# A change to a kernel

A Trainium2 kernel in Tile for eight cores. Each change is traced through the code before it is run; then its result is given, and at the end why.

## The inputs

From the reference program:

~~~python
kernel_name = 'mk_sandwich_d1_jaxref_r8_e93ccf'
~~~

The reference program's inputs, by name, type and shape, before any split over the cores:

~~~text
L0_attn_hidden_states: bfloat16 [2, 2048, 128]
L0_attn_q_w: bfloat16 [128, 128]
L0_attn_q_b: bfloat16 [128]
L0_attn_k_w: bfloat16 [128, 128]
L0_attn_k_b: bfloat16 [128]
L0_attn_v_w: bfloat16 [128, 128]
L0_attn_v_b: bfloat16 [128]
L0_attn_o_w: bfloat16 [128, 128]
L0_attn_o_b: bfloat16 [128]
L0_ffn_Wqkv: bfloat16 [6, 128, 3072]
L0_ffn_q_scale: bfloat16 [6, 64]
L0_ffn_k_scale: bfloat16 [6, 64]
L0_ffn_Wo: bfloat16 [6, 1024, 128]
L0_ffn_ln_g: bfloat16 [6, 128]
L0_ffn_ln_b: bfloat16 [6, 128]
L0_ffn_W1: bfloat16 [6, 128, 682]
L0_ffn_b1: bfloat16 [6, 682]
L0_ffn_W2: bfloat16 [6, 341, 128]
L0_ffn_b2: bfloat16 [6, 128]
~~~

## The kernel

This version passes the check below.

~~~python
import numpy as np
import ml_dtypes
import concourse.bass as bass
from contextlib import ExitStack
from concourse import mybir
from concourse.ap import AP
F32 = mybir.dt.float32
BF = mybir.dt.bfloat16
AF = mybir.ActivationFunctionType
OP = mybir.AluOpType
AX = mybir.AxisListType
NT = 768
NA = 832
DEPTH = 6
SPACE = 17.0
SYNC = mybir.DependencyInfo(mybir.DependencyClass.Sync, mybir.DependencyReason.DATA)
NEG = -30000.0
def input_shard_spec():
    return {}
def _bf(a):
    return np.ascontiguousarray(a).astype(ml_dtypes.bfloat16)
def _rot_tables():
    half = np.arange(0, 64, 2, dtype=np.float64)
    inv_freq = 1.0 / 10000.0 ** (half / 64)
    base = (half + 0.4 * 64) / (1.4 * 64)
    def mat(pos, sign):
        fr = pos * inv_freq
        sc = base ** (sign * pos / 16.0)
        c = np.cos(fr) * sc
        s = np.sin(fr) * sc
        m = np.zeros((128, 128))
        for h in range(2):
            o = 64 * h
            for d in range(32):
                m[o + d, o + d] = c[d]
                m[o + d + 32, o + d + 32] = c[d]
                m[o + d + 32, o + d] = -s[d]
                m[o + d, o + d + 32] = s[d]
        return m
    tq = np.stack([mat(p, 1.0) for p in range(64)], axis=1)
    tk = np.stack([mat(p, -1.0) for p in range(-32, 64)], axis=1)
    return _bf(tq), _bf(tk)
def _consts():
    kk = np.arange(128)[:, None]
    r64 = np.arange(64)[None, :]
    mA = np.where((kk >= r64) & (kk <= r64 + 64), 0.0, NEG)
    kb = (np.arange(128) % 64)[:, None]
    r32 = np.arange(32)[None, :]
    mB = np.where((kb >= r32) & (kb <= r32 + 32), 0.0, NEG)
    maskA = np.tile(mA, (1, 8))
    maskB = np.tile(mB, (1, 16))
    ident = np.eye(128)
    onesm = np.full((128, 128), 1.0 / 128)
    hm = np.zeros((128, 16))
    for h in range(16):
        hm[8 * h : 8 * h + 8, h] = 1.0
    return _bf(np.concatenate([maskA, maskB, ident, onesm, hm], axis=1))
def _valids():
    v = np.ones((8, 128, 32), np.float32)
    for c in range(8):
        vl = 0.0 if c % 4 == 0 else 1.0
        vr = 0.0 if c % 4 == 3 else 1.0
        v[c, :, 0] = vl
        v[c, :, 1] = vr
        for m in range(12):
            for p in range(128):
                a = 64 * m + p
                v[c, p, 2 + m] = vl if a < 288 else (vr if a >= 800 else 1.0)
        for f in range(1, 12):
            for p in range(128):
                s = 64 * f - 32 + 32 * (p // 64) + (p % 64)
                v[c, p, 14 + f] = vl if s < 256 else 1.0
    return v
def kernel(tc, ins, outs):
    nc = tc.nc
    out = outs[0]
    tq_np, tk_np = _rot_tables()
    c_np = _consts()
    d_tq = nc.inline_tensor(tq_np, name="rot_q")
    d_tk = nc.inline_tensor(tk_np, name="rot_k")
    d_c = nc.inline_tensor(c_np, name="cst_bf")
    d_v = nc.inline_tensor(_valids(), name="cst_valid")
    d_id = nc.inline_tensor(np.eye(128).astype(np.float32), name="cst_idf")
    x_flat = ins["L0_attn_hidden_states"][:, :, :].flatten_outer_dims()
    pid = nc.partition_id()
    own = pid * 512
    left = ((pid + 7) % 8) * 512
    right = ((pid + 1) % 8) * 512
    with ExitStack() as es:
        cp = es.enter_context(tc.tile_pool(name="cst", bufs=1))
        lw = es.enter_context(tc.tile_pool(name="lw", bufs=2))
        wp = es.enter_context(tc.tile_pool(name="work", bufs=2))
        pq = es.enter_context(tc.tile_pool(name="psQ", bufs=2, space=bass.MemoryType.PSUM))
        pr = es.enter_context(tc.tile_pool(name="psR", bufs=2, space=bass.MemoryType.PSUM))
        po = es.enter_context(tc.tile_pool(name="psO", bufs=2, space=bass.MemoryType.PSUM))
        pm = es.enter_context(tc.tile_pool(name="psM", bufs=2, space=bass.MemoryType.PSUM))
        dp = es.enter_context(tc.tile_pool(name="dram", bufs=3, space=bass.MemoryType.DRAM))
        nc.scalar.preload_act_table_set("natural_log_exp_and_others")
        lwA = lw.tile([128, 3072], BF, tag="wqkv", name="lwA")
        hT = lwA[:, 0:NA]
        QT = lwA[:, NA : 2 * NA]
        KT = lwA[:, 2 * NA : 3 * NA]
        waT = lwA[:, 3 * NA : 3 * NA + 512].rearrange("p (a b) -> p a b", b=128)
        xa = lw.tile([128, 7, 128], BF, tag="wo", name="xa")
        xr = cp.tile([128, 6, 128], BF, name="xr")
        vt = cp.tile([128, 32], F32, name="vt")
        cb = cp.tile([128, 512 + 512 + 128 + 128 + 16], BF, name="cb")
        idf = cp.tile([128, 128], F32, name="idf")
        wa = wp.tile([128, 4, 128], BF, tag="ge", name="wa")
        vob = cp.tile([128, 2, 128], BF, name="vob")
        pr1 = cp.tile([32, 128], BF, name="pr1")
        pr2 = cp.tile([36, 128], BF, name="pr2")
        qkb = cp.tile([128, 2, DEPTH, 64], BF, name="qkb")
        tq = cp.tile([128, 64, 128], BF, name="tq")
        tk = cp.tile([128, 96, 128], BF, name="tk")
        chunks = [(0, 128), (128, 128), (256, 85), (341, 128), (469, 128), (597, 85)]
        nc.gpsimd.memset(pr2[:], 0.0)
        nc.sync.dma_start(out=xa[:, 0:2, :], in_=x_flat[bass.ds(left + 224, 256), :].rearrange("(i p) d -> p i d", p=128))
        nc.sync.dma_start(out=xa[0:32, 2, :], in_=x_flat[bass.ds(left + 480, 32), :])
        nc.sync.dma_start(out=xa[32:128, 2, :], in_=x_flat[bass.ds(own, 96), :])
        nc.sync.dma_start(out=xa[:, 3:6, :], in_=x_flat[bass.ds(own + 96, 384), :].rearrange("(i p) d -> p i d", p=128))
        nc.sync.dma_start(out=xa[0:32, 6, :], in_=x_flat[bass.ds(own + 480, 32), :])
        nc.sync.dma_start(out=xa[32:64, 6, :], in_=x_flat[bass.ds(right, 32), :])
        nc.scalar.dma_start(out=cb[:], in_=d_c[:, :])
        for i, k in enumerate(("q_w", "k_w", "v_w", "o_w")):
            nc.scalar.dma_start(out=wa[:, i, :], in_=ins["L0_attn_" + k][:, :])
        nc.scalar.dma_start(out=vt[:], in_=d_v[bass.ds(pid, 1), :, :].rearrange("o p f -> (o p) f"))
        r = 30
        for k in ("q_b", "k_b"):
            nc.gpsimd.dma_start(out=pr1[r : r + 1, :], in_=ins["L0_attn_" + k][:].unsqueeze(0))
            r += 1
        for i, k in enumerate(("v_b", "o_b")):
            nc.gpsimd.dma_start(out=vob[:, i, :], in_=ins["L0_attn_" + k][:].unsqueeze(0).broadcast_to([128, 128]))
        r = 0
        for k in ("ln_g", "ln_b", "b2"):
            nc.sync.dma_start(out=pr1[r : r + 6, :], in_=ins["L0_ffn_" + k][:, :])
            r += 6
        for k in ("q_scale", "k_scale"):
            for h in range(2):
                nc.sync.dma_start(out=pr1[r : r + 6, 64 * h : 64 * h + 64], in_=ins["L0_ffn_" + k][:, :])
            r += 6
        nc.sync.dma_start(out=xr[:, 0:2, :], in_=x_flat[bass.ds(left + 256, 256), :].rearrange("(i p) d -> p i d", p=128))
        nc.sync.dma_start(out=xr[:, 2:6, :], in_=x_flat[bass.ds(own, 512), :].rearrange("(i p) d -> p i d", p=128))
        nc.sync.dma_start(out=idf[:], in_=d_id[:, :])
        for i, k in enumerate(("q_scale", "k_scale")):
            nc.sync.dma_start(
                out=qkb[:, i, :, :].rearrange("p l d -> p (l d)"),
                in_=ins["L0_ffn_" + k][:, :].rearrange("l d -> (l d)").unsqueeze(0).broadcast_to([128, 384]),
            )
        for i, (c0, cn) in enumerate(chunks):
            nc.sync.dma_start(out=pr2[6 * i : 6 * i + 6, 0:cn], in_=ins["L0_ffn_b1"][:, c0 : c0 + cn])
        maskA = cb[:, 0:512]
        maskB = cb[:, 512:1024]
        ident = cb[:, 1024:1152]
        onesm = cb[:, 1152:1280]
        hm = cb[:, 1280:1296]
        wqkv, wo, w1, w2 = [], [], [], []
        def load_weights(l):
            eng = nc.gpsimd if l else nc.sync
            t = lw.tile([128, 3072], BF, tag="wqkv", name=f"wqkv{l}")
            eng.dma_start(out=t[:], in_=ins["L0_ffn_Wqkv"][l, :, :])
            wqkv.append(t)
            t = lw.tile([128, 8, 128], BF, tag="wo", name=f"wo{l}")
            eng.dma_start(out=t[:], in_=ins["L0_ffn_Wo"][l, :, :].rearrange("(c p) o -> p c o", p=128))
            wo.append(t)
            t = lw.tile([128, 682], BF, tag="w1", name=f"w1{l}")
            eng.dma_start(out=t[:], in_=ins["L0_ffn_W1"][l, :, :])
            w1.append(t)
            t = lw.tile([128, 3, 128], BF, tag="w2", name=f"w2{l}")
            eng.dma_start(out=t[:, 0:2, :], in_=ins["L0_ffn_W2"][l, 0:256, :].rearrange("(c p) o -> p c o", p=128))
            eng.dma_start(out=t[0:85, 2, :], in_=ins["L0_ffn_W2"][l, 256:341, :])
            w2.append(t)
        eps5 = cp.tile([128, 1], F32, name="eps5")
        nc.vector.memset(eps5[:], 1e-5)
        mvA = wp.tile([128, 7, 2], F32, name="mvA", bufs=1)
        rsA = wp.tile([128, 7], F32, name="rsA", bufs=1)
        nc.vector.memset(mvA[:], 1.0)
        for i in range(7):
            n = 128 if i < 6 else 64
            st = wp.tile([128, 6], F32, tag="bst", name="bst", bufs=4)
            nc.vector.bn_stats(st[0:n], xa[0:n, i, :])
            nc.vector.bn_aggr(mvA[0:n, i, :], st[0:n])
        nc.scalar.activation(rsA[:], mvA[:, :, 1], AF.Ln, bias=eps5[:, 0:1])
        nc.scalar.activation(rsA[:], rsA[:], AF.Exp, scale=-0.5)
        for i in range(7):
            n = 128 if i < 6 else 64
            h = wp.tile([128, 128], BF, tag="onA", name="h")
            nc.vector.tensor_scalar(h[0:n, :], xa[0:n, i, :], mvA[0:n, i, 0:1], rsA[0:n, i : i + 1], OP.subtract, OP.mult)
            tp = pq.tile([128, 1024], BF, tag="q", name="tp")
            nc.tensor.transpose(tp[:, 0:n], h[0:n, :], ident[0:n, 0:n])
            nc.scalar.copy(hT[:, 128 * i : 128 * i + n], tp[:, 0:n])
        tpw = pr.tile([128, 1024], BF, tag="r", name="tpw")
        for i in range(4):
            nc.tensor.transpose(tpw[:, 128 * i : 128 * i + 128], wa[:, i, :], ident)
        nc.vector.tensor_copy(lwA[:, 3 * NA : 3 * NA + 512], tpw[:, 0:512])
        pr1x = cp.tile([32, 128], BF, name="pr1x")
        nc.vector.tensor_copy(pr1x[:], pr1[:])
        tp1 = pm.tile([128, 1024], BF, tag="m", name="tp1")
        nc.tensor.transpose(tp1[:, 0:32], pr1x[:], ident[0:32, 0:32])
        par1 = cp.tile([128, 32], F32, name="par1")
        nc.vector.tensor_copy(par1[:], tp1[:, 0:32])
        for j in range(2):
            sl = slice(416 * j, 416 * j + 416)
            pj = pr.tile([128, 512], F32, tag="r", name="pj")
            nc.tensor.matmul(pj[:, 0:416], waT[:, 0, :], hT[:, sl])
            nc.vector.tensor_scalar(QT[:, sl], pj[:, 0:416], par1[:, 30:31], 1.0 / np.sqrt(8.0), OP.add, OP.mult)
            pk = po.tile([128, 512], F32, tag="o", name="pk")
            nc.tensor.matmul(pk[:, 0:416], waT[:, 1, :], hT[:, sl])
            nc.scalar.activation(KT[:, sl], pk[:, 0:416], AF.Identity, bias=par1[:, 31:32])
        nc.vector.tensor_scalar(KT[:, 0:288], KT[:, 0:288], vt[:, 0:1], None, OP.mult)
        nc.vector.tensor_scalar(KT[:, 800:832], KT[:, 800:832], vt[:, 1:2], None, OP.mult)
        nc.gpsimd.tensor_copy(tk[:, 0, 0:1], hT[:, 0:1])
        nc.gpsimd.tensor_copy(tq[:, 0, 0:1], hT[:, 0:1])
        load_weights(0)
        nc.sync.dma_start(out=tk[:], in_=d_tk[:, :, :])
        nc.sync.dma_start(out=tq[:], in_=d_tq[:, :, :])
        def late_params():
            pr2x = wp.tile([36, 128], BF, tag="onA", name="pr2x")
            nc.vector.tensor_copy(pr2x[:], pr2[:])
            nc.tensor.transpose(tp1[:, 64:100], pr2x[:], ident[0:36, 0:36])
            nc.vector.tensor_copy(par2[:], tp1[:, 64:100])
            nc.vector.tensor_copy(lnb_bf[:], par1[:, 6:12])
            nc.vector.tensor_tensor(qk_t[:], par1[:, 18:30], par1[:, 18:30], OP.mult)
            nc.vector.tensor_scalar(qk_t[:], qk_t[:], 1e-12, 2e-6, OP.is_lt, OP.mult)
            nc.vector.tensor_tensor(qk_fix[:], par1[:, 18:30], qk_t[:], OP.add)
            nc.vector.tensor_tensor(qk_t[:], qk_fix[:], qk_fix[:], OP.mult)
            nc.vector.reciprocal(iqk2[:], qk_t[:])
            nc.gpsimd.memset(wss[:], 0.0)
            for i in range(4):
                for h in range(2):
                    nc.gpsimd.tensor_copy(wss[64 * h : 64 * h + 64, :, i, 4 * h + i], iqk2[64 * h : 64 * h + 64, 6 * (i // 2) : 6 * (i // 2) + 6])
            qkt = wp.tile([128, 768], BF, tag="ge", name="qkt")
            qkf = qkb[:].rearrange("p a l d -> p (a l d)")
            nc.gpsimd.tensor_tensor(qkt[:], qkf, qkf, OP.mult)
            nc.gpsimd.tensor_scalar(qkt[:], qkt[:], 1e-12, 2e-6, OP.is_lt, OP.mult)
            nc.gpsimd.tensor_tensor(qkf, qkf, qkt[:], OP.add)
        par2 = cp.tile([128, 36], F32, name="par2")
        lnb_bf = cp.tile([128, 6], BF, name="lnb_bf")
        qk_fix = cp.tile([128, 12], F32, name="qk_fix")
        qk_t = cp.tile([128, 12], F32, name="qk_t")
        iqk2 = cp.tile([128, 12], F32, name="iqk2")
        wss = cp.tile([128, DEPTH, 4, 32], BF, name="wss")
        def ln_tok(src, dst, n):
            st = wp.tile([128, 6], F32, tag="bst", name="bst", bufs=4)
            mv = wp.tile([128, 2], F32, tag="bmv", name="bmv", bufs=4)
            nc.vector.bn_stats(st[0:n], src)
            nc.vector.bn_aggr(mv[0:n], st[0:n])
            rs = wp.tile([128, 1], F32, tag="rs", name="rs", bufs=4)
            nc.scalar.activation(rs[0:n], mv[0:n, 1:2], AF.Ln, bias=eps5[0:n, 0:1])
            nc.scalar.activation(rs[0:n], rs[0:n], AF.Exp, scale=-0.5)
            nc.vector.tensor_scalar(dst, src, mv[0:n, 0:1], rs[0:n, 0:1], OP.subtract, OP.mult)
        x1 = cp.tile([128, 6, 128], F32, name="x1")
        zT = cp.tile([128, NT], F32, name="zT")
        xsA = cp.tile([128, NT + 1], BF, name="xs0")
        nc.gpsimd.memset(xsA[64:128, 0:1], 0.0)
        def skew(dst, src, a, b):
            nc.gpsimd.tensor_copy(dst[0:64, a:b], src[0:64, a:b])
            nc.gpsimd.tensor_copy(dst[64:128, a + 1 : b + 1], src[64:128, a:b])
            if a < 256 <= b:
                nc.vector.tensor_scalar(dst[64:128, 256:257], dst[64:128, 256:257], vt[64:128, 0:1], None, OP.mult)
        def tile_a(t):
            oA = po.tile([128, 16, 9], F32, tag="o", name="oA")
            for u in range(2):
                m = 2 * t + u
                QX = wp.tile([128, 16, 64], BF, tag="on", name="QX")
                (nc.vector if u else nc.gpsimd).tensor_tensor(
                    QX[:],
                    QT[:, 32 + 64 * m : 96 + 64 * m].unsqueeze(1).broadcast_to([128, 16, 64]),
                    hm.unsqueeze(2).broadcast_to([128, 16, 64]),
                    OP.mult,
                )
                pv = pq.tile([128, 512], F32, tag="q", name="pv")
                nc.tensor.matmul(pv[:, 0:128], hT[:, 64 * m : 64 * m + 128], waT[:, 2, :])
                va = wp.tile([128, 16, 9], BF, tag="va", name="va", bufs=3)
                nc.gpsimd.memset(va[:, :, 8:9], 1.0)
                nc.vector.tensor_tensor(
                    va[:, :, 0:8], pv[:, 0:128].rearrange("p (h d) -> p h d", d=8), vob[:, 0, :].rearrange("p (h d) -> p h d", d=8), OP.add
                )
                if m < 5 or m == 11:
                    nc.vector.tensor_scalar(va[:, :, 0:8], va[:, :, 0:8], vt[:, 2 + m : 3 + m], None, OP.mult)
                yield 0.7
                pT = wp.tile([128, 16, 64], BF, tag="pT", name="pTa", bufs=4)
                for k in range(2):
                    s = pr.tile([128, 512], F32, tag="r", name="s")
                    nc.tensor.matmul(s[:], ident, maskA, start=True, stop=False)
                    nc.tensor.matmul(
                        s[:], KT[:, 64 * m : 64 * m + 128], QX[:, 8 * k : 8 * k + 8, :].rearrange("p h q -> p (h q)"), start=False, stop=True
                    )
                    nc.scalar.activation(pT[:, 8 * k : 8 * k + 8, :].rearrange("p h q -> p (h q)"), s[:], AF.Exp)
                yield 1.3
                for h in range(16):
                    nc.tensor.matmul(oA[64 * u : 64 * u + 64, h, :], pT[:, h, :], va[:, h, :], start=(h == 0), stop=(h == 15), skip_group_check=True)
                yield 0.5
            rd = wp.tile([128, 16], F32, tag="rdA", name="rdA")
            nc.vector.reciprocal(rd[:], oA[:, :, 8])
            on = wp.tile([128, 16, 8], BF, tag="onA", name="onA")
            nc.vector.tensor_tensor(on[:], oA[:, :, 0:8], rd[:].unsqueeze(2).broadcast_to([128, 16, 8]), OP.mult)
            yield 1.0
            tp = pm.tile([128, 1024], BF, tag="m", name="tp")
            nc.tensor.transpose(tp[:, 0:128], on[:].rearrange("p h d -> p (h d)"), ident)
            aT = wp.tile([128, 128], BF, tag="aT", name="aT")
            nc.scalar.copy(aT[:], tp[:, 0:128])
            yield 0.7
            py = pm.tile([128, 512], F32, tag="m", name="py")
            nc.tensor.matmul(py[:, 0:128], aT[:], waT[:, 3, :])
            yo = wp.tile([128, 128], F32, tag="yo", name="yo")
            nc.vector.tensor_tensor(yo[:], py[:, 0:128], vob[:, 1, :], OP.add)
            yield 0.7
            yn = wp.tile([128, 128], F32, tag="yn", name="yn")
            ln_tok(yo[:], yn[:], 128)
            nc.vector.tensor_tensor(x1[:, t, :], yn[:], xr[:, t, :], OP.add)
            yield 2.2
            z = wp.tile([128, 128], F32, tag="yo", name="z")
            ln_tok(x1[:, t, :], z[:], 128)
            yield 2.0
            pz = pm.tile([128, 512], F32, tag="m", name="pz")
            nc.tensor.transpose(pz[:, 0:128], z[:], idf[:])
            nc.vector.tensor_copy(zT[:, 128 * t : 128 * t + 128], pz[:, 0:128])
            skew(xsA, zT, 128 * t, 128 * t + 128)
            yield 1.5
        x = zT
        layers = [dict() for _ in range(DEPTH + 1)]
        layers[0]["xs"] = xsA
        starts = [1, 1, 2, 2, 3, 3]
        def layer_prep(l):
            f0 = starts[l]
            for i in (1, 0):
                wv = wqkv[l][:, 1024 * i : 1024 * i + 1024].rearrange("p (h d) -> p h d", d=64)
                nc.gpsimd.tensor_tensor(wv, wv, qkb[:, i, l, :].unsqueeze(1).broadcast_to([128, 16, 64]), OP.mult)
            pb = pm.tile([128, 512], F32, tag="m", name="pb")
            for i, (c0, cn) in enumerate(chunks):
                nc.tensor.matmul(pb[0:cn, i : i + 1], w1[l][:, c0 : c0 + cn], lnb_bf[:, l : l + 1], start=True, stop=True, skip_group_check=True)
            b1e = wp.tile([128, 6], F32, tag="b1e", name="b1e")
            p2v = par2[:].rearrange("p (c l) -> p c l", l=6)
            for cs, cn in ((slice(0, 2), 128), (slice(3, 5), 128), (slice(2, 3), 85), (slice(5, 6), 85)):
                nc.vector.tensor_tensor(b1e[0:cn, cs], pb[0:cn, cs], p2v[0:cn, cs, l], OP.add)
            layers[l]["wqkf"] = wqkv[l]
            layers[l]["b1e"] = b1e
        def layer_tiles(l):
            f0 = starts[l]
            xsF = wp.tile([128, NT + 1], BF, tag="xsF", name="xsF")
            nc.gpsimd.memset(xsF[64:128, 64 * f0 : 64 * f0 + 1], 0.0)
            layers[l]["xsF"] = xsF
            if l < DEPTH - 1:
                xsN = wp.tile([128, NT + 1], BF, tag="xsA", name="xsA")
                nc.gpsimd.memset(xsN[:, 0 : 64 * f0], 0.0)
                nc.gpsimd.memset(xsN[64:128, 64 * f0 : 64 * f0 + 1], 0.0)
                layers[l + 1]["xs"] = xsN
        def block(l, bi, fa, fb):
            if bi == 0:
                layer_tiles(l)
            L = layers[l]
            xsA, xsF, wqkf, b1e = L["xs"], L["xsF"], L["wqkf"], L["b1e"]
            F = fb - fa
            n = 64 * F
            a = 64 * fa
            nk = n + 32
            J = (F + 1) // 2
            u = F / 4.0
            qkx = wp.tile([128, 16, 288], BF, tag="qkx", name="qkx")
            sqs = {}
            for c in (8, 9, 10, 11, 12, 13, 14, 15, 4, 5, 6, 7, 0, 1, 2, 3):
                p = pq.tile([128, 512], F32, tag="q", name="pqk")
                nc.tensor.matmul(p[:, 0:nk], wqkf[:, 128 * c : 128 * c + 128], xsA[:, a - 32 : a + n])
                nc.scalar.copy(qkx[:, c, 0:nk], p[:, 0:nk])
                if c % 4 == 3:
                    i = c // 4
                    sq = wp.tile([128, 4, 288], BF, tag="sq", name="sq", bufs=3)
                    sqs[i] = sq
                    eng = nc.gpsimd if i in (2, 1) else nc.vector
                    eng.tensor_tensor(sq[:, :, 0:nk], qkx[:, 4 * i : 4 * i + 4, 0:nk], qkx[:, 4 * i : 4 * i + 4, 0:nk], OP.mult)
                yield 0.35 * u
            yield 2.0 * u
            ss = pq.tile([128, 512], F32, tag="q", name="ss")
            for k, i in enumerate((2, 3, 1, 0)):
                for g in range(4):
                    nc.tensor.matmul(
                        ss[32 * g : 32 * g + 32, 0:nk], wss[:, l, i, :], sqs[i][:, g, 0:nk], start=(k == 0), stop=(k == 3), tile_position=(0, 32 * g)
                    )
            lns = wp.tile([128, 288], F32, tag="lns", name="lns")
            nc.vector.tensor_scalar(lns[:, 0:nk], ss[:, 0:nk], 1e-24, None, OP.max)
            nc.scalar.activation(lns[:, 0:nk], lns[:, 0:nk], AF.Ln)
            rin = wp.tile([128, 288], BF, tag="rin", name="rin")
            nc.scalar.activation(rin[:, 0:nk], lns[:, 0:nk], AF.Exp, scale=-0.5)
            rd_d = dp.tile([2, 4, 4, 288], BF, tag="rd_d", name="rd_d")
            for g in range(4):
                nc.sync.dma_start(out=rd_d[:, :, g, 0:nk].rearrange("h i n -> (h i) n"), in_=rin[32 * g : 32 * g + 8, 0:nk])
            rb = wp.tile([128, 16, 288], BF, tag="rb", name="rb")
            for i in (1, 0):
                for h in range(2):
                    src = rd_d[h : h + 1, 2 * i : 2 * i + 2, :, 0:nk].rearrange("h i g n -> h (i g) n").broadcast_to([64, 8, nk])
                    nc.sync.dma_start(out=rb[64 * h : 64 * h + 64, 8 * i : 8 * i + 8, 0:nk], in_=src)
            yield 2.0
            v1, v0 = [], []
            if bi == 0:
                vx = wp.tile([32, 16, 65], BF, tag="vx", name="vx", bufs=1)
                for k in range(2):
                    p = pq.tile([128, 512], F32, tag="q", name="pv0")
                    nc.tensor.matmul(p[0:32, :], xsA[:, a - 32 : a], wqkv[l][:, 2048 + 512 * k : 2560 + 512 * k])
                    nc.scalar.activation(vx[:, 8 * k : 8 * k + 8, 0:64], p[0:32].rearrange("p (h d) -> p h d", d=64), AF.Copy, scale=vt[0:32, 0:1])
                nc.vector.tensor_scalar(vx[:, :, 64:65], vt[0:32, 0:1].unsqueeze(1).broadcast_to([32, 16, 1]), 1e-30, None, OP.max)
                prev = vx[:, :, :]
            else:
                prev = L["vprev"]
            for j in range(J):
                tn = min(128, n - 128 * j)
                v = wp.tile([128, 16, 65], BF, tag="v1", name="v1", bufs=5)
                for k in range(2):
                    p = pq.tile([128, 512], F32, tag="q", name="pvv")
                    nc.tensor.matmul(p[0:tn, :], xsA[:, a + 128 * j : a + 128 * j + tn], wqkv[l][:, 2048 + 512 * k : 2560 + 512 * k])
                    pv3 = p[0:tn].rearrange("p (h d) -> p h d", d=64)
                    if fa < 4:
                        nc.scalar.activation(v[0:tn, 8 * k : 8 * k + 8, 0:64], pv3, AF.Copy, scale=vt[0:tn, 0:1])
                    else:
                        nc.scalar.copy(v[0:tn, 8 * k : 8 * k + 8, 0:64], pv3)
                if fa < 4:
                    nc.vector.tensor_scalar(v[0:tn, :, 64:65], vt[0:tn, 0:1].unsqueeze(1).broadcast_to([tn, 16, 1]), 1e-30, None, OP.max)
                else:
                    nc.gpsimd.memset(v[0:tn, :, 64:65], 1.0)
                w = wp.tile([128, 16, 65], BF, tag="v0", name="v0", bufs=4)
                nc.gpsimd.dma_start(out=w[0:32], in_=prev)
                nc.gpsimd.dma_start(out=w[32:tn], in_=v[0 : tn - 32])
                prev = v[tn - 32 : tn, :, :]
                v1.append(v)
                v0.append(w)
                yield 1.2
            L["vprev"] = prev
            yield 2.0
            qo = wp.tile([128, 8, F, 64], BF, tag="qo", name="qo")
            ko = wp.tile([128, 8, F, 96], BF, tag="ko", name="ko")
            per = min(512 // (8 * F), 16)
            for tab, cbase, pos0, cnt, dst in ((tk, 8, -32, 96, ko), (tq, 0, 0, 64, qo)):
                for r0 in range(0, cnt, per):
                    kk = min(per, cnt - r0)
                    p = pr.tile([128, 512], F32, tag="r", name="prot")
                    for r in range(kk):
                        pos = 32 + pos0 + r0 + r
                        nc.tensor.matmul(
                            p[:, 8 * F * r : 8 * F * r + 8 * F].rearrange("p (c f) -> p c f", f=F),
                            tab[:, r0 + r, :],
                            qkx[:, cbase : cbase + 8, pos : pos + 64 * (F - 1) + 1 : 64],
                            start=(r == 0),
                            stop=True,
                            skip_group_check=True,
                        )
                    rv = rb[:, cbase : cbase + 8, 32 + pos0 + r0 : 32 + pos0 + r0 + kk]
                    rv = AP(rv.tensor, rv.offset, [rv.ap[0], rv.ap[1], (64, F), rv.ap[2]])
                    nc.vector.tensor_tensor(
                        dst[:, :, :, r0 : r0 + kk], p[:, 0 : 8 * F * kk].rearrange("p (r c f) -> p c f r", c=8, f=F), rv, OP.mult
                    )
                    yield 0.6 * kk * F / 64.0
            pts = []
            for j in range(J):
                sp = [pr.tile([128, 512], F32, tag="r", name=f"s{e}") for e in range(2)]
                for e in range(2):
                    nc.tensor.matmul(sp[e][:], ident, maskB, start=True, stop=False, skip_group_check=True)
                for c in range(8):
                    for par in range(2):
                        for fi in range(min(2, F - 2 * j)):
                            for e in range(2):
                                nc.tensor.matmul(
                                    sp[e][64 * fi : 64 * fi + 64, 256 * par + 32 * c : 256 * par + 32 * c + 32],
                                    ko[64 * e : 64 * e + 64, c, 2 * j + fi, 32 * par : 32 * par + 64],
                                    qo[64 * e : 64 * e + 64, c, 2 * j + fi, 32 * par : 32 * par + 32],
                                    start=False,
                                    stop=True,
                                    skip_group_check=True,
                                )
                pT = wp.tile([128, 2, 512], BF, tag="pT", name="pT", bufs=4)
                for e in range(2):
                    nc.scalar.activation(pT[:, e, :], sp[e][:], AF.Exp, scale=8.0)
                pts.append(pT)
                yield 1.5
            oT = wp.tile([128, 8, 2, 2, 64], BF, tag="oT", name="oT", bufs=1)
            for fi in range(min(2, F)):
                Jf = (F - fi + 1) // 2
                np_ = 64 * Jf
                on = wp.tile([128, 16, 64], BF, tag="on", name="on")
                for h0, hn in ((0, 7), (7, 7), (14, 2)):
                    o = po.tile([128, 512], F32, tag="o", name="o")
                    ov = o[:, 0 : 65 * hn].rearrange("p (h d) -> p h d", d=65)
                    for hh in range(hn):
                        h = h0 + hh
                        for j in range(Jf):
                            for par in range(2):
                                r = 32 * (2 * j + par)
                                nc.tensor.matmul(
                                    ov[r : r + 32, hh, :],
                                    pts[j][64 * fi : 64 * fi + 64, h % 2, 256 * par + 32 * (h // 2) : 256 * par + 32 * (h // 2) + 32],
                                    (v1 if par else v0)[j][64 * fi : 64 * fi + 64, h, :],
                                    start=(hh == 0),
                                    stop=True,
                                    skip_group_check=True,
                                )
                    rd = wp.tile([128, 8], F32, tag="rd", name="rd", bufs=4)
                    nc.vector.reciprocal(rd[0:np_, 0:hn], ov[0:np_, :, 64])
                    nc.vector.tensor_tensor(
                        on[0:np_, h0 : h0 + hn, :], ov[0:np_, :, 0:64], rd[0:np_, 0:hn].unsqueeze(2).broadcast_to([np_, hn, 64]), OP.mult
                    )
                    yield 0.7
                tp = pm.tile([128, 1024], BF, tag="m", name="tp")
                for c in range(8):
                    nc.tensor.transpose(
                        tp[:, 128 * c : 128 * c + np_], on[0:np_, 2 * c : 2 * c + 2, :].rearrange("p h d -> p (h d)"), ident[0:np_, 0:np_]
                    )
                nc.scalar.copy(
                    oT[:, :, 0:Jf, fi, :],
                    tp[:].rearrange("p (c t) -> p c t", c=8)[:, :, 0:np_].rearrange("p c (j r) -> p c j r", r=64),
                )
                yield 1.0
            py = pm.tile([128, 512], F32, tag="m", name="py")
            for c in range(8):
                nc.tensor.matmul(py[:, 0:n], wo[l][:, c, :], oT[:, c, :, :, :].rearrange("p j f r -> p (j f r)")[:, 0:n], start=(c == 0), stop=(c == 7))
            nc.vector.tensor_tensor(x[:, a : a + n], py[:, 0:n], x[:, a : a + n], OP.add)
            skew(xsF, x, a, a + n)
            yield 2.5
            pmu = pm.tile([128, 512], F32, tag="m", name="pmu")
            nc.tensor.matmul(pmu[:, 0:n], onesm, xsF[:, a : a + n])
            xc = wp.tile([128, 256], BF, tag="xc", name="xc")
            nc.vector.tensor_tensor(xc[:, 0:n], xsF[:, a : a + n], pmu[:, 0:n], OP.subtract)
            x2 = wp.tile([128, 256], BF, tag="x2", name="x2")
            nc.gpsimd.tensor_tensor(x2[:, 0:n], xc[:, 0:n], xc[:, 0:n], OP.mult)
            yield 1.5
            nc.tensor.matmul(pmu[:, 256 : 256 + n], onesm, x2[:, 0:n])
            lv = wp.tile([128, 256], F32, tag="lv", name="lv")
            nc.scalar.activation(lv[:, 0:n], pmu[:, 256 : 256 + n], AF.Ln, bias=eps5[:, 0:1])
            rsd = wp.tile([128, 256], BF, tag="rsd", name="rsd")
            nc.scalar.activation(rsd[:, 0:n], lv[:, 0:n], AF.Exp, scale=-0.5)
            xn = wp.tile([128, 256], BF, tag="xn", name="xn")
            nc.vector.scalar_tensor_tensor(xn[:, 0:n], xc[:, 0:n], par1[:, l : l + 1], rsd[:, 0:n], OP.mult, OP.mult)
            yield 1.5
            hs = wp.tile([128, 3, 256], BF, tag="hs", name="hs")
            pg = po.tile([128, 512], F32, tag="o", name="pg")
            p3 = po.tile([128, 512], F32, tag="o", name="p3")
            pgv = [pg[:, 0:n], pg[:, 256 : 256 + n], p3[:, 0:n]]
            mm = None
            for i in range(3):
                cn = chunks[i][1]
                mm = nc.tensor.matmul(pgv[i][0:cn], w1[l][:, chunks[3 + i][0] : chunks[3 + i][0] + cn], xn[:, 0:n], start=True, stop=True)
            ge = wp.tile([128, 3, 256], BF, tag="ge", name="ge")
            gl = []
            for i in range(3):
                cn = chunks[i][1]
                gl.append(nc.scalar.activation(ge[0:cn, i, 0:n], pgv[i][0:cn], AF.Gelu, bias=b1e[0:cn, 3 + i : 4 + i]))
            for i in range(2):
                tc.add_manual_dep(gl[i].ins, mm.ins.name, SYNC, reason="gelu run")
            with tc.issue_after(gl[2].ins):
                nc.scalar.preload_act_table_set("natural_log_exp_and_others")
            nc.tensor.matmul(p3[0:85, 256 : 256 + n], w1[l][:, 256:341], xn[:, 0:n], start=True, stop=True)
            pa = po.tile([128, 512], F32, tag="o", name="pa")
            pav = [pa[:, 0:n], pa[:, 256 : 256 + n], p3[:, 256 : 256 + n]]
            for i in range(2):
                nc.tensor.matmul(pav[i], w1[l][:, chunks[i][0] : chunks[i][0] + 128], xn[:, 0:n], start=True, stop=True)
            for i in (2, 0, 1):
                cn = chunks[i][1]
                nc.vector.scalar_tensor_tensor(hs[0:cn, i, 0:n], pav[i][0:cn], b1e[0:cn, i : i + 1], ge[0:cn, i, 0:n], OP.add, OP.mult)
            yield 3.0
            p2 = pm.tile([128, 512], F32, tag="m", name="p2")
            for i in range(3):
                cn = chunks[i][1]
                nc.tensor.matmul(p2[:, 0:n], w2[l][0:cn, i, :], hs[0:cn, i, 0:n], start=(i == 0), stop=(i == 2))
            nc.vector.scalar_tensor_tensor(x[:, a : a + n], p2[:, 0:n], par1[:, 12 + l : 13 + l], x[:, a : a + n], OP.add, OP.add)
            if l < DEPTH - 1:
                skew(layers[l + 1]["xs"], x, a, a + n)
            yield 1.0
        mine = cp.tile([128, 4, 128], BF, name="mine")
        def final(t):
            pz = pm.tile([128, 512], F32, tag="m", name="pz")
            nc.tensor.transpose(pz[:, 0:128], x[:, 256 + 128 * t : 384 + 128 * t], idf[:])
            zf = wp.tile([128, 128], F32, tag="yo", name="zf")
            nc.vector.tensor_copy(zf[:], pz[:, 0:128])
            yield 0.5
            zn = wp.tile([128, 128], F32, tag="yn", name="zn")
            ln_tok(zf[:], zn[:], 128)
            nc.vector.tensor_tensor(mine[:, t, :], zn[:], x1[:, 2 + t, :], OP.add)
            yield 1.0
        def prep(l):
            if l == 0:
                late_params()
            else:
                load_weights(l)
            layer_prep(l)
            yield 0.1
        tasks = []
        for t in range(6):
            tasks.append((("A", t), [], 5.0, tile_a, (t,)))
            if t == 0:
                tasks.append((("prep", 0), [], 0.0, prep, (0,)))
            if t % 2 == 1:
                bi = t // 2
                fa, fb = ((1, 4), (4, 8), (8, 12))[bi]
                tasks.append((("B", 0, bi), [("A", t - 1), ("A", t), ("prep", 0)], 0.0, block, (0, bi, fa, fb)))
        for l in range(1, DEPTH):
            fr = [(starts[l], 4), (4, 8), (8, 12)]
            for bi, (fa, fb) in enumerate(fr):
                deps = [("B", l - 1, bi), ("prep", l)] + ([("B", l - 1, bi - 1)] if bi else [])
                tasks.append((("B", l, bi), deps, SPACE * max(0.5, (fb - fa) / 4.0), block, (l, bi, fa, fb)))
        out_tasks = []
        for tk_ in tasks:
            out_tasks.append(tk_)
            if tk_[0][0] == "B" and tk_[0][2] == 2 and tk_[0][1] < DEPTH - 1:
                l = tk_[0][1]
                pre = [("B", l - 1, 2)] if l else [("A", 5)]
                out_tasks.append((("prep", l + 1), pre, 0.0, prep, (l + 1,)))
        for t in range(4):
            out_tasks.append((("F", t), [("B", DEPTH - 1, 1 + t // 2)], 0.0, final, (t,)))
        done_at = {}
        live = []
        ready_t = 0.0
        nxt = 0
        while nxt < len(out_tasks) or live:
            cand = None
            if nxt < len(out_tasks):
                key, deps, space, fn, args = out_tasks[nxt]
                if all(d in done_at for d in deps):
                    cand = max([ready_t] + [done_at[d] for d in deps])
            tl = min((z[0] for z in live), default=None)
            if cand is not None and (tl is None or cand <= tl):
                live.append([cand, nxt, fn(*args), key])
                ready_t = cand + space
                nxt += 1
                continue
            it = min(live, key=lambda z: (z[0], z[1]))
            try:
                it[0] += next(it[2])
            except StopIteration:
                live.remove(it)
                done_at[it[3]] = it[0]
        every = wp.tile([128, 8, 512], BF, tag="rb", name="every")
        with tc.collective(replica_groups=[list(range(8))], shared_outs=[every[:]], sems=1) as cc:
            (recv,) = cc.sems
            cc.remote_dma_broadcast_einops(every[:], mine[:].rearrange("p t d -> p (t d)"), remote_sem=recv, repeat="R p f -> S p R f")
            cc.wait_inc(recv, 16, acquire=[every[:]])
        nc.sync.dma_start(
            out=out[:, :, :].flatten_outer_dims().rearrange("(r t p) d -> p r t d", t=4, p=128),
            in_=every[:].rearrange("p r (t d) -> p r t d", d=128),
        )
~~~

## The check

Each version is built for the chip and then run in the instruction-level simulator with its race detector on. The run must end, and the outputs must be finite and agree with the reference within bounds. A version can fail by a data race, a semaphore race, a deadlock, NaN or inf, wrong values, a read of memory that it has not written, or a refusal by the build. The simulator fills memory that was never written with NaN and refuses most reads of bytes that still belong to an earlier tile. Tile gives a tile its slot at its first write; tiles of one tag take their slots in the order in which the code first writes them, while other ready work may be reordered; a deadlock over slots is found when the kernel is built.

## Change 1, to the kernel above

~~~diff
--- before.py
+++ after.py
@@ -93,7 +93,19 @@
         pq = es.enter_context(tc.tile_pool(name="psQ", bufs=2, space=bass.MemoryType.PSUM))
         pr = es.enter_context(tc.tile_pool(name="psR", bufs=2, space=bass.MemoryType.PSUM))
         po = es.enter_context(tc.tile_pool(name="psO", bufs=2, space=bass.MemoryType.PSUM))
-        pm = es.enter_context(tc.tile_pool(name="psM", bufs=2, space=bass.MemoryType.PSUM))
+        pm = es.enter_context(tc.tile_pool(name="psM", bufs=1, space=bass.MemoryType.PSUM))
+        pw = es.enter_context(tc.tile_pool(name="psW", bufs=1, space=bass.MemoryType.PSUM))
+        keep = pw.tile([128, 512], F32, name="keep")
+        def warm(src, times=1):
+            n = int(np.prod(src.shape[1:]))
+            with tc.high_priority(offset=-60):
+                for _ in range(times):
+                    o = keep[:, 0:n]
+                    if len(src.shape) == 3:
+                        o = o.rearrange("p (a b) -> p a b", b=src.shape[2])
+                    if len(src.shape) == 4:
+                        o = o.rearrange("p (a b c) -> p a b c", b=src.shape[2], c=src.shape[3])
+                    nc.tensor.matmul(o, cb[:, 1024:1152], src, start=True, stop=True, skip_group_check=True)
         dp = es.enter_context(tc.tile_pool(name="dram", bufs=3, space=bass.MemoryType.DRAM))
         nc.scalar.preload_act_table_set("natural_log_exp_and_others")
         lwA = lw.tile([128, 3072], BF, tag="wqkv", name="lwA")
@@ -189,6 +201,7 @@
             tp = pq.tile([128, 1024], BF, tag="q", name="tp")
             nc.tensor.transpose(tp[:, 0:n], h[0:n, :], ident[0:n, 0:n])
             nc.scalar.copy(hT[:, 128 * i : 128 * i + n], tp[:, 0:n])
+            warm(hT[:, 0 : 128 * i + n] if i < 4 else hT[:, 128 * i + n - 512 : 128 * i + n], 2)
         tpw = pr.tile([128, 1024], BF, tag="r", name="tpw")
         for i in range(4):
             nc.tensor.transpose(tpw[:, 128 * i : 128 * i + 128], wa[:, i, :], ident)
@@ -287,6 +300,7 @@
                         s[:], KT[:, 64 * m : 64 * m + 128], QX[:, 8 * k : 8 * k + 8, :].rearrange("p h q -> p (h q)"), start=False, stop=True
                     )
                     nc.scalar.activation(pT[:, 8 * k : 8 * k + 8, :].rearrange("p h q -> p (h q)"), s[:], AF.Exp)
+                    warm(pT[:, 8 * k : 8 * k + 8, :])
                 yield 1.3
                 for h in range(16):
                     nc.tensor.matmul(oA[64 * u : 64 * u + 64, h, :], pT[:, h, :], va[:, h, :], start=(h == 0), stop=(h == 15), skip_group_check=True)
@@ -363,6 +377,8 @@
                 p = pq.tile([128, 512], F32, tag="q", name="pqk")
                 nc.tensor.matmul(p[:, 0:nk], wqkf[:, 128 * c : 128 * c + 128], xsA[:, a - 32 : a + n])
                 nc.scalar.copy(qkx[:, c, 0:nk], p[:, 0:nk])
+                if c % 2:
+                    warm(qkx[:, c, 0:nk])
                 if c % 4 == 3:
                     i = c // 4
                     sq = wp.tile([128, 4, 288], BF, tag="sq", name="sq", bufs=3)
@@ -448,6 +464,7 @@
                     nc.vector.tensor_tensor(
                         dst[:, :, :, r0 : r0 + kk], p[:, 0 : 8 * F * kk].rearrange("p (r c f) -> p c f r", c=8, f=F), rv, OP.mult
                     )
+                    warm(dst[:, :, :, r0 : r0 + kk])
                     yield 0.6 * kk * F / 64.0
             pts = []
             for j in range(J):
@@ -469,6 +486,8 @@
                 pT = wp.tile([128, 2, 512], BF, tag="pT", name="pT", bufs=4)
                 for e in range(2):
                     nc.scalar.activation(pT[:, e, :], sp[e][:], AF.Exp, scale=8.0)
+                warm(pT[:, 0, :])
+                warm(pT[:, 1, :])
                 pts.append(pT)
                 yield 1.5
             oT = wp.tile([128, 8, 2, 2, 64], BF, tag="oT", name="oT", bufs=1)
~~~

### Trace

1. The diff, in order.
   - Hunk 1: pool `psM` goes from `bufs=2` to `bufs=1`. A new pool `psW` holds `keep` `[128, 512]` F32, and `warm` issues matmuls of `cb[:, 1024:1152]` with a given `src` into `keep`.
   - Hunk 2: `warm(..., 2)` on `hT` slices.
   - Hunk 3: `warm(pT[:, 8*k:8*k+8, :])` in `tile_a`.
   - Hunk 4: `warm(qkx[:, c, 0:nk])` for odd `c`.
   - Hunk 5: `warm(dst[:, :, :, r0:r0+kk])` after each rotation group.
   - Hunk 6: `warm(pT[:, 0, :])` and `warm(pT[:, 1, :])`.

2. PSUM space. Banks are psQ 2, psR 2, psO 2, psM 1 and psW 1, which is 8. A `[128, 512]` F32 tile is 2 KiB, and a `[128, 1024]` BF tile is also 2 KiB. The Trainium skill's PSUM page gives 8 banks of 2 KiB per partition, so the count fits exactly.

3. Are the `warm` operands legal and written?
   - `cb` is written by one DMA before the loop, and `ident` is already read from the same bytes.
   - `hT`: for i=0 the slice is 0:128, for i=3 it is 0:512, for i=4 it is 128:640, and for i=6 (n=64) it is 320:832. All were copied by trip i, and n is at most 512.
   - `pT` in `tile_a`: 8*64 = 512 columns, written by the Exp just above.
   - `qkx`: nk is at most 288.
   - `dst` for F=4: 8*4*16 = 512 columns; for F=3: 8*3*16 = 384. The output is split as a, b, c to match.
   - All moving operands are bf16 in SBUF, and the output is F32 in one bank. Every one uses `start=True`, so nothing accumulates.
   - `keep` has TensorE as its only user, and nothing reads it. The matmuls all use the full 128 rows, so no two row tiles meet in its bank.

4. Does `tp1` block tag "m" for ever? It is written early, and again by `late_params` at `tp1[:, 64:100]`. In the planner `A0` starts at 0 and reaches its reciprocal step at 5.0 and its `tp` step at 6.0. `prep 0` is launched at 5.0 with `A1`, and its first step runs `late_params` before `pb` in `layer_prep`. So the last read of `tp1` comes in code order before `pb` and before the first `tp` of `tile_a`. With one slot this still moves.

5. Does `pmu`, kept across `yield 1.5`, lock itself out? Its second half needs `x2`, and its reader needs `lv`. Neither needs another "m" tile. An "m" tile of another task that falls in that gap waits, while `x2`, the matmul and Ln remain ready and may be scheduled past it. No cycle forms here.

6. The other long chain: `tp` in `block` is read only by `nc.scalar.copy(oT[:, :, 0:Jf, fi, :], ...)`. `oT` is `tag="oT", bufs=1`. An `oT` slot is freed after the `py` matmuls, and `py` is itself a tile of tag "m". Question: can a second block's `tp` be written in code order between the first block's `oT` write and its `py`? If so, that `tp` holds the only "m" slot while its reader waits for `oT`, and the earlier block's `py` waits for "m". The planner's times decide.

7. Block offsets for F=3 (u=0.75, J=2):
   - c loop 16*0.35*0.75 = 4.2, then 1.5 gives 5.7, 2.0 gives 7.7, two v trips give 10.1, and 2.0 gives 12.1.
   - Rotation: `per` = min(21, 16) = 16, so 10 trips of 0.45 give 16.6.
   - Scores 2*1.5 give 19.6, and three trips of 0.7 give 21.7: first `tp`.
   - 1.0 and 2.1 give 24.8: second `tp`. Another 1.0 gives 25.8: `py`. The end is 35.3.

   For F=4 (u=1): 5.6, 7.6, 9.6, 12.0, 14.0. Rotation is 10 trips of 0.6, giving 20.0. Scores give 23.0, first `tp` is at 25.1, second `tp` at 28.2, `py` at 29.2, and the end at 38.7.

8. Start times.
   - `tile_a` lasts 5.0+1.0+0.7+0.7+2.2+2.0+1.5 = 13.1.
   - `A0` starts at 0 and `A1` at 5, which is done at 18.1. Tasks are launched strictly in list order, so `B(0,0)` starts at 18.1 with space 0.
   - `A2` starts at 18.1 and `A3` at 23.1, done at 36.2. `B(0,1)` starts at 36.2.
   - `A4` starts at 36.2 and `A5` at 41.2, done at 54.3. `B(0,2)`, with (8,12) and F=4, starts at 54.3.
   - `prep 1` depends on `("A", 5)`, so it starts at 54.3 and is done at 54.4.
   - `B(0,0)` ended at 18.1+35.3 = 53.4, so `B(1,0)`, with (1,4) and F=3, starts at 54.4.

9. Tag "m" around that point, in code order:
   - `B(1,0)`: first `tp` at 54.4+21.7 = 76.1, whose copy takes `oT`.
   - `B(1,0)`: second `tp` at 79.2.
   - `B(0,2)`: first `tp` at 54.3+25.1 = 79.4.
   - `B(1,0)`: `py` at 80.2.

   The margins are 0.2 and 0.8, far above float error. `B(0,1)` had its `py` at 36.2+29.2 = 65.4, so its `oT` is already gone.

10. Following the slots: the second `tp` of `B(1,0)` is copied and frees "m". The next first write of tag "m" is the `tp` of `B(0,2)`. Its copy writes a new `oT`, whose only slot still belongs to `B(1,0)` until the `py` matmuls have read it. That `py` cannot get "m" until the `tp` of `B(0,2)` is released. The order within a tag is fixed by code order, so reordering other ready work cannot put `py` first. With two "m" slots `py` took the other one; with one it cannot. The cycle is closed.

11. The warm sites add TensorE reads of `hT`, `pT`, `qkx`, `qo` and `ko`, which delay a release but take no slot of another tag. `keep` has its own pool. None of them breaks the cycle.

12. Weighing: the operands and the eight banks look sound. The one certain fault is the mutual wait between tag "m" (one slot) and tag "oT" (one slot) when `B(0,2)` overtakes the `py` of `B(1,0)`. It does not depend on runtime timing, since the Python planner fixes the order. The forecast is a deadlock over slots, found when the kernel is built.

Verdict before the run: it deadlocks (chance of passing: 4 in 100).

### Result

The version deadlocked.

~~~text
concourse.bass_interp.DeadlockException: Deadlock detected!
Tile xsF_4564 (needed by I-4565, InstMemset from kernel.py::356) is waiting for a slot of tag 'xsF' (without tag= or offset=, a tile's tag is its name) of pool 'work' (bufs=2); all of that tag's slots are held by xsF_1892, xsF_556.
Tile xsA_4566 (needed by I-4567, InstMemset from kernel.py::360) is waiting for a slot of tag 'xsA' (without tag= or offset=, a tile's tag is its name) of pool 'work' (bufs=2); all of that tag's slots are held by xsA_1894, xsA_558.
Tile wo2_4543 (needed by I-4544, InstDMACopy from kernel.py::176) is waiting for a slot of tag 'wo' of pool 'lw' (bufs=2); all of that tag's slots are held by wo0_284, wo1_1871.
Tile w12_4545 (needed by I-4546, InstDMACopy from kernel.py::179) is waiting for a slot of tag 'w1' of pool 'lw' (bufs=2); all of that tag's slots are held by w10_286, w11_1873.
Tile w22_4547 (needed by I-4548, InstDMACopy from kernel.py::182) is waiting for a slot of tag 'w2' of pool 'lw' (bufs=2); all of that tag's slots are held by w20_288, w21_1875.
Tile wqkv3_6459 (needed by I-6460, InstDMACopy from kernel.py::173) is waiting for a slot of tag 'wqkv' of pool 'lw' (bufs=2); all of that tag's slots are held by wqkv1_1869, wqkv2_4541.
Tile py_3507 (needed by I-3508, InstMatmult from kernel.py::532) is waiting for a slot of tag 'm' of pool 'psM' (bufs=1); all of that tag's slots are held by tp_3484.
Tile oT_3345 (needed by I-3493, InstTensorCopy from kernel.py::525) is waiting for a slot of tag 'oT' (without tag= or offset=, a tile's tag is its name) of pool 'work' (bufs=1); all of that tag's slots are held by oT_3065.
If the tiles on a line above must be live at the same time, raise bufs= for their tag or give some of them another tag.
Core 0, ins I-3509, InstMatmult from kernel.py::532 deadlocked waiting for instruction I-3508, InstMatmult from kernel.py::532 to start in instruction I-3509
[cut]
~~~

## Trying a fix

Step 10 found this fault, and the planner order is step 9's. `py_3507` waits for "m", held by `tp_3484`, whose copy into `oT_3345` waits for `oT_3065`, which that `py` must read. The repair emits each `oT`, from first copy to `py`, without a yield between.

~~~diff
--- before.py
+++ after.py
@@ -492,4 +492,5 @@
                 yield 1.5
             oT = wp.tile([128, 8, 2, 2, 64], BF, tag="oT", name="oT", bufs=1)
+            gap = []
             for fi in range(min(2, F)):
                 Jf = (F - fi + 1) // 2
@@ -517,5 +518,8 @@
                         on[0:np_, h0 : h0 + hn, :], ov[0:np_, :, 0:64], rd[0:np_, 0:hn].unsqueeze(2).broadcast_to([np_, hn, 64]), OP.mult
                     )
-                    yield 0.7
+                    if fi:
+                        gap.append(0.7)
+                    else:
+                        yield 0.7
                 tp = pm.tile([128, 1024], BF, tag="m", name="tp")
                 for c in range(8):
@@ -527,5 +531,5 @@
                     tp[:].rearrange("p (c t) -> p c t", c=8)[:, :, 0:np_].rearrange("p c (j r) -> p c j r", r=64),
                 )
-                yield 1.0
+                gap.append(1.0)
             py = pm.tile([128, 512], F32, tag="m", name="py")
             for c in range(8):
@@ -533,5 +537,6 @@
             nc.vector.tensor_tensor(x[:, a : a + n], py[:, 0:n], x[:, a : a + n], OP.add)
             skew(xsF, x, a, a + n)
-            yield 2.5
+            for d in gap + [2.5]:
+                yield d
             pmu = pm.tile([128, 512], F32, tag="m", name="pmu")
             nc.tensor.matmul(pmu[:, 0:n], onesm, xsF[:, a : a + n])
~~~

No other block's `tp` can now fall between an `oT` write and its `py`, so one slot of each tag suffices. The held yields follow in the same order, so later planner times stay. No memory is added. `pmu` still spans a yield, but its remaining work needs no further "m" tile. The residual risk is another code-order overlap that two "m" slots hid, or a fault in the warm matmuls, which no complete run has yet tested. Chance of passing: 83 in 100.

The patched version passed the check.

The run confirms that keeping each `oT` between yields cures the fault with every `warm` call and one "m" slot kept; the patched version was not run on a chip. It gives up the planner's interleaving of other tasks from a block's first `tp` to its `py`. `pmu` still spans `yield 1.5`, which this check accepts and no run tested alone.

## Why change 1 failed

The rule comes from the check's statement: tiles of one tag are first written in code order. A tile that holds a tag's only slot must not wait, through its reader, for a tile whose user stands later in that tag's order.

`oT` had one slot before the change too, and the planner already put the other block's `tp` ahead of `py`. The second slot of `psM` protected these lines, because `py` could take it while that `tp` waited.

On a chip. The build stops while the instructions are being ordered, so no program exists and nothing reaches a chip.

The trace in hindsight. Steps 6 to 10 decided it: the planner times recount to 79.2, 79.4 and 80.2. The two score trips and the three PV trips behind 21.7 and 25.1 also recount.

The result confirms that the build stops on slots. The printed part of the message names no wait on `keep` or on `tp1`. The patched version keeps every `warm` call and one "m" slot and passes, which settles the doubts of steps 3, 4, 5 and 11 for this check.

To carry over. When a change lowers `bufs` of a tag that interleaved generators share, work out the code order of that tag's first writes. Check whether a tile whose reader waits for a slot of another tag can fall before the tile whose writer or reader would free that slot.
